# A change to a kernel

A Trainium2 kernel in raw Bass. Each change is traced through the code before it is run; then its result is given, and at the end why.

## The inputs

From the reference program:

~~~python
kernel_name = 'mk_adj_resnorm_d4_adj_r2_3e4c7f'
~~~

The reference program's inputs, by name, type and shape:

~~~text
x: float32 [512, 128]
adj: int32 [512, 512]
L0_gnn_edge_table: float32 [262144, 128]
L0_gnn_w_ih: float32 [384, 128]
L0_gnn_w_hh: float32 [384, 128]
L0_gnn_b_ih: float32 [384]
L0_gnn_b_hh: float32 [384]
L1_gnn_Wq: float32 [128, 128]
L1_gnn_Wk: float32 [128, 128]
L1_gnn_Wv: float32 [128, 128]
L1_gnn_W1: float32 [128, 128]
L1_gnn_b1: float32 [128]
L1_gnn_W2: float32 [128, 128]
L1_gnn_b2: float32 [128]
L2_gnn_W: float32 [128, 128]
L2_gnn_a: float32 [256, 1]
L3_gnn_W_l: float32 [128, 128]
L3_gnn_W_r: float32 [128, 128]
L3_gnn_W_v: float32 [128, 128]
L3_gnn_a: float32 [32]
L3_gnn_ln_g: float32 [128]
L3_gnn_ln_b: float32 [128]
~~~

## The kernel

This version passes the check below. Parts that the changes do not touch are left out, as marked.

~~~python
import concourse.bass as bass
from concourse import mybir
from contextlib import ExitStack
def bass_gnn_resnorm_stack(nc, x, x_t, adj, edge_table, w_ih_t, w_hh_t, b_ih, b_hh, wq_t, wk_t, wv_t, w1, b1, w2,
                           b2, w_gat, w_gat_t, a_gat, w_l, w_r, w_v, a_l3, ln_g, ln_b, out):
    fp32, bf16, fp16, i32 = mybir.dt.float32, mybir.dt.bfloat16, mybir.dt.float16, mybir.dt.int32
    ALU = mybir.AluOpType
    ACT = mybir.ActivationFunctionType
    AX = mybir.AxisListType
    P = 128
    N, H = x.shape
    T = N // P
# ... lines 13 to 22 left out
    DMA = 16
# ... lines 24 to 41 left out
    LAST_UNIT = [max(k for k, parts in enumerate(UNITS) for part in parts if part[0] == i) for i in range(T)]
    GROUPS = [[(k, range(c0, c0 + n)) for k, parts in enumerate(UNITS) for (a, b, c0, n) in parts if a == i]
# ... lines 44 to 61 left out
    with ctx:
        def sb(name, shape, dt):
            return ctx.enter_context(nc.sbuf_tensor(name, shape, dt))
# ... lines 65 to 69 left out
        ident = sb("ident", [P, P], fp32)
# ... lines 71 to 74 left out
        ones_row = sb("ones_row", [1, P], fp32)
# ... lines 76 to 82 left out
        mark = sb("mark", [P, 2, 2, 32], bf16)
        A = sb("A", [P, T, N], i32)
        x0 = sb("x0", [P, T, H], fp32)
        gru_bias = sb("gru_bias", [1, 2, 3 * H], fp32)
        bias_row = sb("bias_row", [1, 4 * H], fp32)
        wqkv_t = sb("wqkv_t", [P, 3, H], fp32)
# ... lines 89 to 96 stand in the diff
        wa = sb("wa", [P, 2], fp32)
        w3 = sb("w3", [P, 3, H], fp32)
        a3 = sb("a3", [P, HEADS], fp32)
        a3w = sb("a3w", [P, 2, 32], fp32)
        gb = sb("gb", [P, 2, H], fp32)
        early = sb("early", [P, 2560], fp32)
# ... lines 103 to 139 left out
        cand = sb("cand", [P, T, H], fp32)
        u = sb("u", [P, T, H], fp32)
        xs = [x0] + [sb(f"x{n}", [P, T, H], fp32) for n in (1, 2, 3)]
# ... lines 143 to 148 left out
        vv = sb("vv", [P, T, H], fp32)
        ht = sb("ht", [P, N], fp32)
# ... lines 151 to 153 left out
        rinv = sb("rinv", [P, T], fp32)
        att = A[:, :, :].bitcast(fp32)
# ... lines 156 to 159 left out
        att_t = arena[:, 0:2048].rearrange("p (t j) -> p t j", t=T)
# ... lines 161 to 169 left out
        run_max = att[:, 0, :]
        seg_max = att[:, 1, :]
        prob = (att[:, 2, :], pen1[:, 0, :])
        last_max = (att[:, 3, :], pen1[:, 1, :])
# ... lines 174 to 188 left out
        gen_den = arena[:, 1704:1720]
        gen_inv = arena[:, 1720:1736].rearrange("p (t h) -> p t h", t=T)
        bank = ctx.enter_context(nc.psum_tensor("bank", [P, 8, 512], fp32))
        AGG, ROWS, XROWS, SMALL, GATES, MARKS = 0, (1, 2), (3, 4), 5, (6, 7, 1, 2), (2, 5)
        found = [bank[:, b, 0:CH * 2].rearrange("p (c k) -> p c k", c=CH) for b in ROWS]
        starts = bank[:, SMALL, 80:96].rearrange("p (t b) -> p t b", t=T)
# ... lines 195 to 200 stand in the diff
        PROJ = (4, 5, 6, 7)
        Z, SCORE, VROWS, TURN, V_SUM = (0, 1, 7), (2, 3), (4, 5), 6, 7
        def by_head(rows):
            return rows.rearrange("p s (h d) -> p s h d", d=D + 1)
        part0 = bank[:, 0:2, :].rearrange("p b k -> p (b k)")[:, 0:188 * MOST].rearrange("p (s k) -> p s k", k=188)[:, :, 0:ROW]
        parts = bank[:, 2:8, :].rearrange("p b (s k) -> p (b s) k", k=256)[:, :, 0:ROW]
# ... lines 207 to 211 left out
        def S(name):
            if name not in sems:
                sems[name] = sem(name)
            return sems[name]
# ... lines 216 to 222 left out
        X_GROUPS = ((0, 2), (2, 3), (3, 4))
# ... lines 224 to 226 left out
        def _(sp):
# ... lines 228 to 231 left out
            sp.dma_start(gru_bias[0:1, 1, :], b_ih.rearrange("(o n) -> o n", o=1)).then_inc(S("gru_bias_in"), DMA)
            sp.dma_start(x0_t, x_t).then_inc(S("gru_in"), DMA)
            sp.dma_start(whh, w_hh_t).then_inc(S("gru_in"), DMA)
            sp.dma_start(wih, w_ih_t).then_inc(S("gru_in"), DMA)
            for n, w in enumerate((wq_t, wk_t, wv_t)):
# ... lines 237 to 244 stand in the diff
            sp.dma_start(ag[:, 1:2], a_gat[H:2 * H, :]).then_inc(S("l2_in"), DMA)
            for n, w in enumerate((w_l, w_r, w_v)):
                sp.dma_start(w3[:, n, :], w).then_inc(S("l3_in"), DMA)
            for n, w in enumerate((ln_g, ln_b)):
                sp.dma_start(gb[:, n, :], w.rearrange("(o n) -> o n", o=1).broadcast_to([P, H])).then_inc(S("l3_in"), DMA)
# ... lines 250 to 255 left out
            with sp.If(hard > 0):
                with sp.Fori(0, N) as j:
# ... lines 258 to 261 left out
                    sp.dma_start(gen_x, x[bass.ds(k, 1), :].broadcast_to([P, H])).then_inc(S("gen_x_in"), DMA)
                sp.wait_ge(S("gen_rows_ready"), 1)
                for h in range(HEADS):
                    sp.dma_start(gen_a[:, h * D:(h + 1) * D],
                                 a_l3.rearrange("(o n) -> o n", o=1).broadcast_to([P, D])).then_inc(S("gen_a_in"), DMA)
# ... lines 267 to 269 left out
                with sp.Fori(0, N) as j:
                    k = sp.snap(j + 0)
                    sp.wait_ge(S("gen_r_free"), k + 1)
                    sp.dma_start(gen_row, rv_dram[bass.ds(k, 1), :].broadcast_to([P, 2 * H])).then_inc(S("gen_r_in"), DMA)
                with sp.Fori(0, N) as j:
                    k = sp.snap(j + 0)
                    sp.wait_ge(S("gen_v_free"), k + 1)
                    sp.dma_start(gen_row, rv_dram[bass.ds(k, 1), :].broadcast_to([P, 2 * H])).then_inc(S("gen_v_in"), DMA)
# ... lines 278 to 284 left out
        def _(pool):
# ... lines 286 to 295 left out
            for k, parts in enumerate(UNITS):
# ... lines 297 to 314 left out
                        in_offset=bass.IndirectOffsetOnAxis(ap=edge_at[:, k, c:c + 1], axis=0),
                        bounds_check=t_last, oob_is_err=False).then_inc(
                            S(f"gathered{k}" if k < U - 1 else f"gathered{k}_{c}"), DMA)
            def norm_power(n, a, b):
                pool.wait_ge(S("variance_ready"), n)
# ... lines 320 to 328 stand in the diff
                pool.wait_ge(S("v_taken"), k + 1)
                rows = by_head(vp[:, k * CH:(k + 1) * CH, 0:HW])
                G.tensor_tensor(rows[:, :, :, 0:D], t_edge[:, k, :, :].rearrange("p c (h d) -> p c h d", d=D),
                                rows[:, :, :, D:D + 1].broadcast_to([P, CH, HEADS, D]), ALU.mult).then_inc(S("pool_weighed"), 1)
            for k in range(1, ROUND[1], 2):
                weigh_rows(k)
            for n, (a, b) in enumerate(LAST_NORMS):
                norm_power(1 + 3 * len(X_GROUPS) + n, a, b)
        @block.vector
        def _(dve):
            link = chain(dve, "vector_steps")
# ... lines 340 to 342 left out
            link(V.memset(keep16[:, :], 1.0))
            V.memset(keep16[:, 0::P], 0.0)
            V.memset(ones_row[:, :], 1.0)
# ... lines 346 to 352 left out
            V.tensor_scalar(ident[:, :], iota1[:, :], node1[:, 0:1], None, ALU.is_equal)
            V.tensor_scalar(before16[:, :], iota1[:, :], node1[:, 0:1], None, ALU.is_gt)
            V.tensor_scalar(col_of[:, 0:1], node1[:, :], -1.0, None, ALU.add)
            V.tensor_scalar(row_of[:, 0:1], node1[:, :], -1.0, float(N), ALU.add, ALU.mult)
            link(V.tensor_copy(row_of[:, 1:2], node1[:, :]))
            V.memset(squares[:, 0:1], 0.0).then_inc(S("constants_ready"), 1)
            def count(t, a, b):
                kept = bank[:, KEPT, a * P:b * P] if t else keep16[:, a * P:b * P]
                return V.tensor_tensor_scan(cum[:, t, a * P:b * P], kept, nz[:, t, a * P:b * P], 0.0, ALU.mult, ALU.add)
            def halves(t, a, b):
                V.tensor_scalar(half[:, t, a:b], cum[:, t, (a + 1) * P - 1:b * P:P], 0.5, -0.5, ALU.mult,
                                ALU.add).then_inc(S("cum_ready"), 1)
# ... lines 365 to 367 left out
            def ranks(t):
                dve.wait_ge(S("nz_ready"), t)
                dve.wait_ge(S("kept_ready"), 1)
                link(count(t, 0, T))
                halves(t, 0, T)
            def centres(t, a, b):
# ... lines 374 to 376 left out
                V.scalar_tensor_tensor(centre[:, t, a:b], half[:, t, a:b], 1.0, starts[:, t, a:b], ALU.add,
                                       ALU.add).then_inc(S("centres_ready"), 1)
            def block_ranks(t, a, b):
                for c in range(a, b):
                    V.scalar_tensor_tensor(rank[:, t, c * P:(c + 1) * P], cum[:, t, c * P:(c + 1) * P],
                                           starts[:, t, c:c + 1], nz[:, t, c * P:(c + 1) * P], ALU.add,
                                           ALU.mult).then_inc(S("rank_ready"), 1)
# ... lines 384 to 386 left out
            def row_hots(k):
                for n, (a, b, c0, w) in enumerate(UNITS[k]):
# ... lines 389 to 395 left out
            def edge_list(k):
                dve.wait_ge(S("found_done"), k + 1)
                V.tensor_tensor(edge_at[:, k, :], found[k % 2][:, :, 0], corner[:, k * CH:(k + 1) * CH],
                                ALU.add).then_inc(S("edges_ready"), 1)
            def row_columns(k):
                dve.wait_ge(S("found_done"), k + 1)
                V.tensor_tensor(to_row[:, k, :, :], iota1[:, :].unsqueeze(1).broadcast_to([P, CH, P]),
                                found[k % 2][:, :, 1:2].broadcast_to([P, CH, P]), ALU.is_equal).then_inc(S("to_row_ready"), 1)
            def products(k):
# ... lines 405 to 407 left out
                V.tensor_tensor(t_edge[:, k, :, :], t_edge[:, k, :, :], xrows, ALU.mult).then_inc(S("products_ready"), CH)
            def last_products(c):
# ... lines 410 to 412 left out
                V.tensor_tensor(t_edge[:, k, c, :], t_edge[:, k, c, :], bank[:, XROWS[k % 2], c * H:(c + 1) * H],
                                ALU.mult).then_inc(S("products_ready"), 1)
# ... lines 415 to 420 left out
            def odd_flag():
                dve.wait_ge(S("odd_summed"), T)
                link(V.tensor_reduce(flag[:, 0:1], odd_row[:, :], AX.X, ALU.max))
                link(V.tensor_scalar(flag[:, 1:2], flag[:, 0:1], -N / 4.0, None, ALU.add))
                V.tensor_scalar(odd16[:, :], flag[:, 1:2], 1.0, None, ALU.min).then_inc(S("odd_ready"), 1)
            def control():
                dve.wait_ge(S("odds_done"), 1)
                link(V.tensor_reduce(flag[:, 2:3], totals, AX.X, ALU.max))
                link(V.tensor_tensor(flag[:, 3:4], flag[:, 2:3], odds, ALU.max))
                link(V.tensor_scalar(hard_f[:, :], flag[:, 3:4], 1.0, None, ALU.min))
                V.tensor_copy(ctl[0:1, 0:1], hard_f[0:1, :]).then_inc(S("control_ready"), 1)
                link(V.tensor_scalar(easy[:, :], hard_f[:, :], -1.0, 1.0, ALU.mult, ALU.add))
            def biases():
                dve.wait_ge(S("gru_bias_in"), 2 * DMA)
                V.tensor_tensor(bias_row[0:1, 0:2 * H], gru_bias[0:1, 0, 0:2 * H], gru_bias[0:1, 1, 0:2 * H], ALU.add)
                V.tensor_copy(bias_row[0:1, 2 * H:4 * H], gru_bias[0:1, :, 2 * H:3 * H]).then_inc(S("bias_row_ready"), 1)
            def degrees():
                V.tensor_reduce(deg[:, :], cum[:, :, P - 1::P], AX.X, ALU.add).then_inc(S("deg_ready"), 1)
            def marks():
                for m, sign in enumerate((1.0, -1.0)):
                    for g in range(2):
                        V.tensor_scalar(mark[:, m, g, g * HEADS:(g + 1) * HEADS],
                                        node1[:, 0:1].broadcast_to([P, HEADS]), sign, None,
                                        ALU.mult).then_inc(S("marks_ready"), 1)
# ... lines 445 to 447 left out
            def empty_rows():
                dve.wait_ge(S("deg_ready"), 1)
                link(V.tensor_scalar(empty[:, :], deg[:, :], 0.5, None, ALU.is_lt))
                for t in range(T):
                    V.tensor_scalar(empty_diag[:, t, :], ident[:, :], empty[:, t:t + 1], None,
                                    ALU.mult).then_inc(S("empty_ready"), 1)
            def general_sums(hard):
                with dve.If(hard > 0):
# ... lines 456 to 458 left out
                    with dve.Fori(0, N) as j:
                        k = dve.snap(j + 0)
                        V.tensor_scalar(gen_val, A[:, :, bass.ds(k, 1)].rearrange("p t o -> p (t o)"), 1.0, None,
                                        ALU.mult).then_inc(S("gen_steps"), 1)
# ... lines 463 to 465 left out
                        for t in range(T):
                            V.scalar_tensor_tensor(gen_p[:, t, :], gen_t[:, t, :], gen_val[:, t:t + 1], gen_x, ALU.mult,
                                                   ALU.mult).then_inc(S("gen_steps"), 1)
                        dve.wait_ge(S("gen_steps"), k * 6 + 6)
                        V.tensor_tensor(gen_acc, gen_acc, gen_p, ALU.add).then_inc(S("gen_steps"), 1)
# ... lines 471 to 478 left out
            def take_sums(t):
                dve.wait_ge(S("agg_done"), t + 1)
                V.scalar_tensor_tensor(agg_t[:, t * P:(t + 1) * P], bank[:, AGG, t * P:(t + 1) * P], easy[:, 0:1],
                                       agg_gen[:, t * P:(t + 1) * P], ALU.mult, ALU.add).then_inc(S("agg_taken"), 1)
            def cuts(m):
# ... lines 484 to 486 left out
                V.tensor_scalar(cut[:, m, 1:N], cut[:, m, 1:N], FAR, None, ALU.mult).then_inc(S("cut_ready"), 1)
            def candidate(t):
# ... lines 489 to 491 left out
                V.scalar_tensor_tensor(cand[:, t, :], cand[:, t, :], 0.5, bank[:, g, 3 * H:4 * H], ALU.mult,
                                       ALU.add).then_inc(S("cand_arg"), 1)
# ... lines 494 to 496 left out
            def tile_stats(n, t):
                dve.wait_ge(S("u_ready"), (n - 1) * T + t + 1)
                V.bn_stats(stats[:, t, :], u[:, t, :]).then_inc(S("stats_done"), 1)
            def state(t):
                dve.wait_ge(S("cand_tanh"), t + 1)
                link(V.tensor_tensor(cand[:, t, :], cand[:, t, :], rz[:, t, H:2 * H], ALU.mult))
                V.scalar_tensor_tensor(u[:, t, :], u[:, t, :], 0.5, cand[:, t, :], ALU.mult,
                                       ALU.add).then_inc(S("u_ready"), 1)
            link(first_nz(0, 1))
            link(count(0, 0, 1))
# ... lines 507 to 511 left out
            link(first_nz(1, T))
            link(count(0, 1, 2))
            row_hots(0)
            link(count(0, 2, T))
# ... lines 516 to 562 left out
            def variance(n, a, b):
                for t in range(a, b):
                    dve.wait_ge(S("stats_done"), (n - 1) * T + t + 1)
                    last = V.bn_aggr(mv[:, t, :], stats[:, t, :])
                link(last)
                V.tensor_scalar(var_eps[:, a:b], mv[:, a:b, 1], LN_EPS, None, ALU.add).then_inc(S("variance_ready"), 1)
            def normalise(dst, power, a, b):
                dve.wait_ge(S("rstd_ready"), power)
                for t in range(a, b):
                    V.tensor_scalar(dst[:, t, :], u[:, t, :], mv[:, t, 0:1], rstd[:, t:t + 1], ALU.subtract,
                                    ALU.mult).then_inc(S("x_ready"), 1)
# ... lines 574 to 580 left out
            tile_stats(1, 0)
# ... lines 582 to 587 left out
            tile_stats(1, 1)
            products(U - 2)
            variance(1, 0, 2)
# ... lines 591 to 599 left out
            tile_stats(1, 2)
            variance(1, 2, 3)
            normalise(xs[1], 1, 0, 2)
            normalise(xs[1], 2, 2, 3)
# ... lines 604 to 606 left out
            tile_stats(1, 3)
            variance(1, 3, 4)
            normalise(xs[1], 3, 3, 4)
            def copy_att(layer, t):
                dve.wait_ge(S(f"att_t_done{layer}"), t + 1)
                V.tensor_copy(att_t[:, :, t * P:(t + 1) * P],
                              bank[:, t % 2, :].rearrange("p (a b) -> p a b", a=T)).then_inc(S(f"att_t_v{layer}"), 1)
            dve.wait_ge(S("pen_ready"), 2 * T)
            def mask1(t):
                dve.wait_ge(S("scores1"), t + 1)
# ... lines 617 to 636 stand in the diff
                    residual(t)
                    tile_stats(n, t)
                variance(n, 0, 2)
                residual(2)
                tile_stats(n, 2)
                normalise(xs[n], first, 0, 2)
                variance(n, 2, 3)
                residual(3)
                tile_stats(n, 3)
# ... lines 646 to 652 stand in the diff
                link(V.scalar_tensor_tensor(leak[:, t, :], bank[:, S2, :], s1[:, t:t + 1], low[:, :], ALU.add, ALU.min))
                V.tensor_tensor_reduce(out=att[:, t, :], in0=leak[:, t, :], in1=pen2[:, t, :], scale=1.0,
                                       scalar=3.0e38, op0=ALU.add, op1=ALU.min,
                                       accum_out=negmax[:, t:t + 1]).then_inc(S("masked2"), 1)
            def residual2(t):
                dve.wait_ge(S("exp2"), t + 1)
                link(V.reciprocal(rinv[:, t:t + 1], sums[:, t:t + 1]))
                dve.wait_ge(S("l2_out"), t + 1)
                V.scalar_tensor_tensor(u[:, t, :], bank[:, OUT2[t], 0:H], rinv[:, t:t + 1], xs[2][:, t, :], ALU.mult,
                                       ALU.add).then_inc(S("u_ready"), 1)
            for t in range(T):
                mask2(t)
            copy_att(2, 2)
            norm_of_layer(3, residual2)
# ... lines 667 to 684 left out
            def general_attention():
                step = S("gen_steps3")
                heads = "p t (h d) -> p t h d"
                with dve.If(hard > 0):
                    dve.wait_ge(S("parts_ready"), T)
                    V.tensor_tensor(rest[:, :, :], rest[:, :, :], pieces[:, 0, :, :], ALU.add).then_inc(step, 1)
# ... lines 691 to 695 left out
                    with dve.Fori(0, N) as j:
# ... lines 697 to 700 left out
                        V.tensor_scalar(gen_pen, gen_nz, 1.0, L3_MASK, ALU.subtract, ALU.mult).then_inc(step, 1)
                        dve.wait_ge(S("gen_r_in"), k * DMA + DMA)
                        V.tensor_tensor(gen_z, rest[:, :, 0:H], gen_row[:, 0:H].unsqueeze(1).broadcast_to([P, T, H]),
                                        ALU.add).then_inc(step, 1)
                        dve.wait_ge(step, k * 8 + 5)
                        V.scalar_tensor_tensor(gen_z, gen_z, ALPHA, gen_z, ALU.mult, ALU.max).then_inc(step, 1)
                        dve.wait_ge(step, k * 8 + 6)
                        V.tensor_tensor(gen_z, gen_z, gen_a.unsqueeze(1).broadcast_to([P, T, H]),
                                        ALU.mult).then_inc(step, 1)
                        dve.wait_ge(step, k * 8 + 7)
                        V.tensor_reduce(gen_s, gen_z.rearrange(heads, d=D), AX.X, ALU.add).then_inc(step, 1)
                        dve.wait_ge(step, k * 8 + 8)
                        V.tensor_tensor(gen_s, gen_s, gen_nz.unsqueeze(2).broadcast_to([P, T, HEADS]),
                                        ALU.mult).then_inc(step, 1)
                        dve.wait_ge(step, k * 8 + 9)
                        V.tensor_tensor(gen_e[:, :, bass.ds(k, 1)].rearrange("p (t h) o -> p t (h o)", t=T), gen_s,
                                        gen_pen.unsqueeze(2).broadcast_to([P, T, HEADS]), ALU.add).then_inc(step, 1)
# ... lines 718 to 722 left out
                    with dve.Fori(0, N) as j:
                        k = dve.snap(j + 0)
                        V.tensor_scalar(gen_s.rearrange("p t h -> p (t h)"),
                                        gen_e[:, :, bass.ds(k, 1)].rearrange("p g o -> p (g o)"), 1.0, None,
                                        ALU.mult).then_inc(step, 1)
                        dve.wait_ge(step, k * 6 + (8 * N + 3))
                        dve.wait_ge(S("gen_v_in"), k * DMA + DMA)
                        for t in range(T):
                            V.tensor_tensor(gen_z[:, t, :].rearrange("p (h d) -> p h d", d=D),
                                            gen_row[:, H:2 * H].rearrange("p (h d) -> p h d", d=D),
                                            gen_s[:, t, :].unsqueeze(2).broadcast_to([P, HEADS, D]),
                                            ALU.mult).then_inc(step, 1)
                        dve.wait_ge(step, k * 6 + (8 * N + 7))
                        V.tensor_tensor(gen_sum, gen_sum, gen_z, ALU.add).then_inc(step, 1)
# ... lines 737 to 741 left out
                    V.tensor_copy(empty_diag[:, :, :], ident[:, :].unsqueeze(1).broadcast_to([P, T, P]))
                    for t in range(T):
                        V.tensor_tensor(gen_rows[:, t, :].rearrange("p (h d) -> p h d", d=D),
                                        gen_sum[:, t, :].rearrange("p (h d) -> p h d", d=D),
                                        gen_inv[:, t, :].unsqueeze(2).broadcast_to([P, HEADS, D]),
                                        ALU.mult).then_inc(S("gen_done"), 1)
# ... lines 748 to 751 left out
            def forward(m):
                dve.wait_ge(S("scored"), ROUND[m + 1])
                link(V.tensor_tensor_scan(run_max, cut[:, m, 0:N], bank[:, SCORE[m], :], FAR, ALU.add, ALU.max))
            def backward(m):
                link(V.tensor_tensor_scan(seg_max[:, ::-1], cut[:, m, 1:N + 1][:, ::-1], run_max[:, ::-1], FAR, ALU.add,
# ... lines 757 to 759 left out
            def last_maxima(m):
                V.scalar_tensor_tensor(last_max[m], cut[:, m, 1:N + 1], 0.0, seg_max, ALU.is_lt,
                                       ALU.mult).then_inc(S("last_ready"), 1)
# ... lines 763 to 769 left out
            def weigh_rows(k):
# ... lines 771 to 774 left out
                V.tensor_tensor(rows[:, :, :, 0:D], t_edge[:, k, :, :].rearrange("p c (h d) -> p c h d", d=D),
                                rows[:, :, :, D:D + 1].broadcast_to([P, CH, HEADS, D]), ALU.mult).then_inc(S("weighed"), 1)
            def take_all_rows():
                dve.wait_ge(S("v_summed"), 1)
                V.tensor_tensor(by_head(all_rows[:, :, 0:HW])[:, :, :, 0:D],
                                bank[:, V_SUM, 0:H].rearrange("p (h d) -> p h d", d=D).unsqueeze(1).broadcast_to(
                                    [P, T, HEADS, D]), gen_rows[:, :, :].rearrange("p t (h d) -> p t h d", d=D),
                                ALU.add).then_inc(S("all_rows_ready"), 1)
# ... lines 783 to 797 left out
            def result(m):
                a, b, part = sets[m]
                rows = weighed[m][:, :, :]
                groups = split(rows, m)
# ... lines 802 to 810 left out
                V.tensor_tensor(u[:, a:b, :].rearrange("p t (h d) -> p t h d", h=HEADS), total[:, :, :, 0:D],
                                rinv3[:, a:b, :].unsqueeze(3).broadcast_to([P, b - a, HEADS, D]),
                                ALU.mult).then_inc(S("u_ready"), b - a)
            norms = [0]
            def spread(m):
# ... lines 816 to 822 left out
                V.tensor_scalar(var_eps[:, a:b], mv[:, a:b, 1], LN_EPS, None, ALU.add).then_inc(S("variance_ready"), 1)
# ... lines 824 to 838 left out
            def last_norm(m, power):
                dve.wait_ge(S("rstd_ready"), power)
                for t in range(*sets[m][0:2]):
                    V.tensor_scalar(u[:, t, :], u[:, t, :], mv[:, t, 0:1], rstd[:, t:t + 1], ALU.subtract,
                                    ALU.mult).then_inc(S("out_ready"), 1)
# ... lines 844 to 881 left out
        def _(act):
            Sc = nc.scalar
            def take_signs(t):
                act.wait_ge(S(f"adj_in{t}"), DMA)
                Sc.activation(nz[:, t, :], A[:, t, :], ACT.Sign).then_inc(S("signs_ready"), 1)
            def take_ones(t):
                act.wait_ge(S("signs_ready"), t)
                Sc.activation(nz[:, t, :], nz[:, t, :], ACT.Abs).then_inc(S("nz_ready"), 1)
# ... lines 890 to 892 left out
            def nearness(k):
                for (a, b, c0, w) in UNITS[k]:
# ... lines 895 to 898 left out
                    Sc.activation(near[:, k % 3, c0 * P:(c0 + w) * P], place[:, at:at + w * P], ACT.Abs,
                                  bias=centre[:, a, b:b + 1], scale=-1.0).then_inc(S("near_ready"), 1)
            def x_part(n):
# ... lines 902 to 905 left out
                Sc.copy(xp[:, n, :, :], x0[:, :, :] if n == 0 else x_rest).then_inc(S("x_part_ready"), 1)
            def odd_rows():
                for t in range(T):
                    if t:
                        act.wait_ge(S("odd_summed"), t)
                    Sc.activation(squares[:, :], A[:, t, :], ACT.Square, bias=half_neg[:, 0:1],
                                  accum_out=odd_row[:, t:t + 1]).then_inc(S("odd_summed"), 1)
            def gate_tanh(t):
                act.wait_ge(S("gates_ready"), t + 1)
                Sc.activation(rz[:, t, :], bank[:, GATES[t], 0:2 * H], ACT.Tanh, scale=0.5).then_inc(S("rz_tanh"), 1)
            def cand_tanh(t):
                act.wait_ge(S("cand_arg"), t + 1)
                Sc.activation(cand[:, t, :], cand[:, t, :], ACT.Tanh).then_inc(S("cand_tanh"), 1)
            def penalty1(t):
                Sc.activation(pen1[:, t, :], A[:, t, :], ACT.Sign, bias=half_neg[:, 0:1],
                              scale=1.0).then_inc(S("mask_signs"), 1)
                act.wait_ge(S("mask_signs"), t + 1)
                Sc.activation(pen1[:, t, :], pen1[:, t, :], ACT.Copy, bias=0.5 * L1_MASK,
                              scale=-0.5 * L1_MASK).then_inc(S("pen_ready"), 1)
            def penalty2(t):
                act.wait_ge(S("pen_ready"), t + 1)
                Sc.mul(pen2[:, t, :], pen1[:, t, :], L2_MASK / L1_MASK).then_inc(S("pen_ready"), 1)
# ... lines 928 to 944 left out
            Sc.copy(w_qk[:, :], bank[:, GATES[1], 128:128 + H])
            Sc.copy(w_v1[:, :], bank[:, GATES[1], 256:256 + H])
            Sc.mul(wa[:, 0:1], bank[:, GATES[1], 384:385], ALPHA - 1.0)
            Sc.mul(wa[:, 1:2], bank[:, GATES[1], 385:386], -1.0).then_inc(S("weights_ready"), 1)
            act.wait_ge(S("weights_ready"), 1)
            Sc.activation(a2rep[:, :], zeros[:, 0:P], ACT.Identity, bias=wa[:, 1:2]).then_inc(S("a2_ready"), 1)
# ... lines 951 to 954 left out
            def take_marks(m):
                act.wait_ge(S("rows_marked"), m + 1)
                Sc.copy(row_mark[:, m, :], bank[:, MARKS[m], :]).then_inc(S("marked"), 1)
# ... lines 958 to 966 left out
            def take_xt(n, g):
                a, b = X_GROUPS[g]
                act.wait_ge(S("xt_done"), len(X_GROUPS) * (n - 1) + g + 1)
                Sc.copy(xt[:, a * P:b * P], bank[:, X_T[n][g], a * P:b * P]).then_inc(S("xt_ready"), 1)
# ... lines 971 to 977 left out
            hard = act.value_load(ctl[0:1, 0:1], min_val=0, max_val=1)
            def copy_att(layer, t):
                act.wait_ge(S(f"att_t_done{layer}"), t + 1)
                Sc.copy(att_t[:, :, t * P:(t + 1) * P],
                        bank[:, t % 2, :].rearrange("p (a b) -> p a b", a=T)).then_inc(S(f"att_t_a{layer}"), 1)
# ... lines 983 to 1014 stand in the diff
                act.wait_ge(S("s2_done"), n)
                Sc.mul(low[:, a * P:b * P], bank[:, S2, a * P:b * P], ALPHA).then_inc(S("low_ready"), 1)
            take_xt(2, 0)
            take_low(1, 0, 2)
            take_xt(2, 1)
# ... lines 1020 to 1022 left out
            Sc.copy(vv[:, :, :], bank[:, WH, :].rearrange("p (t h) -> p t h", t=T)).then_inc(S("wh_copied"), 1)
            exp_att(2, 0)
            exp_att(2, 1)
            copy_att(2, 0)
            exp_att(2, 2)
            copy_att(2, 1)
            exp_att(2, 3)
            copy_att(2, 3)
            def first_part(t):
                act.wait_ge(S("proj_done"), t + 1)
                Sc.copy(pieces[:, 0, t, :], bank[:, PROJ[t], 0:3 * H]).then_inc(S("part0"), 1)
            def second_part(t):
                act.wait_ge(S("rest_ready"), t + 1)
                Sc.copy(pieces[:, 1, t, :], rest[:, t, :]).then_inc(S("part1"), 1)
            def leak_half(k):
# ... lines 1038 to 1042 left out
                Sc.mul(leak6[:, (k + 3) % 6, :], bank[:, Z[k % len(Z)], :], ALPHA).then_inc(S("leak_half"), 1)
# ... lines 1044 to 1055 left out
            with act.If(hard > 0):
                act.wait_ge(S("gen_max_ready"), 1)
                for g in range(T * HEADS):
                    Sc.activation(gen_e[:, g, :], gen_e[:, g, :], ACT.Exp, bias=gen_max[:, g:g + 1],
# ... lines 1060 to 1063 left out
            def take_v(k):
                act.wait_ge(S("v_rows_done"), k + 1)
                Sc.copy(t_edge[:, k, :, :], bank[:, VROWS[k % 2], :].rearrange("p (c h) -> p c h", c=CH)).then_inc(
                    S("v_taken"), 1)
            def to_prob(m):
                act.wait_ge(S("less_max"), m + 1)
                Sc.activation(prob[m], prob[m], ACT.Exp).then_inc(S("prob_ready"), 1)
            def take_max(m):
                act.wait_ge(S("max_turned"), m + 1)
                for g, n in seats(m):
                    k = ROUND[m] + 4 * g
                    Sc.copy(vp[:, k * CH:(k + n) * CH, HW:ROW].rearrange("p (q c) h -> p c q h", c=CH),
# ... lines 1076 to 1091 left out
            def seg_weights(m):
                act.wait_ge(S("far_ready"), m + 1)
                Sc.activation(seg_w[m][:, :, :], seg_pen[m][:, :, :], ACT.Exp).then_inc(S("seg_exp"), 1)
# ... lines 1095 to 1099 left out
        def _(pe):
            MM = nc.tensor.matmul
            pe.wait_ge(S("constants_ready"), 1)
            def keep_warm(count, b):
                for _ in range(count):
                    MM(bank[:, b, :], ones16[:, :], keep16[:, :], start=True, stop=True)
            keep_warm(1, 7)
            def tile_starts(t, a, b):
# ... lines 1108 to 1110 left out
                MM(starts[:, t, a:b], before16[:, :], cum[:, t, (a + 1) * P - 1:b * P:P], start=True, stop=False,
                   skip_group_check=True)
                MM(starts[:, t, a:b], ones16[0:1, :], shift16[0:1, t, a:b], start=False, stop=True,
                   skip_group_check=True).then_inc(S("starts_ready"), 1)
            def ranks(k):
# ... lines 1116 to 1119 left out
                for (a, b, c0, w) in UNITS[k]:
                    pe.wait_ge(S("rank_ready"), a * T + b + 1)
                    last = MM(bank[:, ROWS[k % 2], c0 * P:(c0 + w) * P], rank[:, a, b * P:(b + 1) * P],
                              hot_row[:, k, c0 * P:(c0 + w) * P], start=True, stop=True)
                last.then_inc(S("ranks_done"), 1)
            def find(k):
                pe.wait_ge(S("hot_col_ready"), k + 1)
                for c in range(CH):
                    MM(found[k % 2][:, c, :], hot_row[:, k, c * P:(c + 1) * P], row_of[:, :], start=True, stop=False,
                       skip_group_check=True)
                    last = MM(found[k % 2][:, c, :], hot_col[:, k, c * P:(c + 1) * P], col_of[:, :], start=False, stop=True,
                              skip_group_check=True)
# ... lines 1132 to 1142 left out
            def sum_rows(k):
# ... lines 1144 to 1146 left out
                for c, (a, b) in enumerate(tiles_of(k)):
                    pe.wait_ge(S("products_ready"), k * CH + (CH if k < U - 1 else c + 1))
                    last = MM(bank[:, AGG, a * P:(a + 1) * P], t_edge[:, k, c, :], to_row[:, k, c, :], start=False,
                              stop=False, skip_group_check=True)
                if k in LAST_UNIT:
                    last.then_inc(S("agg_done"), 1)
            def hidden_gates(t):
# ... lines 1154 to 1162 left out
                MM(bank[:, g, :], ones_row[0:1, :], bias_row[0:1, :], start=True, stop=False, skip_group_check=True)
                MM(bank[:, g, 0:3 * H], x0_t[:, t * P:(t + 1) * P], whh, start=False, stop=False,
                   skip_group_check=True)
            def gates(t):
                g = GATES[t]
                pe.wait_ge(S("agg_taken"), t + 1)
                MM(bank[:, g, 0:2 * H], agg_t[:, t * P:(t + 1) * P], wih[:, 0:2 * H], start=False, stop=False,
                   skip_group_check=True)
                MM(bank[:, g, 3 * H:4 * H], agg_t[:, t * P:(t + 1) * P], wih[:, 2 * H:3 * H], start=False, stop=True,
                   skip_group_check=True).then_inc(S("gates_ready"), 1)
            def weight_products():
                pe.wait_ge(S("l1_in"), 7 * DMA)
                MM(bank[:, GATES[1], 128:128 + H], wqkv_t[:, 0, :], wqkv_t[:, 1, :], start=True, stop=True)
                MM(bank[:, GATES[1], 256:256 + H], wqkv_t[:, 2, :], w12[:, 0, :], start=True, stop=True)
                pe.wait_ge(S("l2_in"), 4 * DMA)
                MM(bank[:, GATES[1], 384:386], wg_t[:, :], ag[:, :], start=True, stop=True).then_inc(S("weights_done"), 1)
            def control():
                pe.wait_ge(S("rooms_ready"), T * T)
                pe.wait_ge(S("rank_ready"), T * T)
                MM(totals, ones16[:, :], cum.rearrange("p t j -> p (t j)")[:, P - 1::P], start=True, stop=False,
                   skip_group_check=True)
                MM(totals, ones16[0:1, :], room16[0:1, :], start=False, stop=True, skip_group_check=True)
                pe.wait_ge(S("odd_ready"), 1)
                MM(odds, ones16[:, :], odd16[:, :], start=True, stop=True).then_inc(S("odds_done"), 1)
            def mark_rows(m):
                pe.wait_ge(S("marks_ready"), 4)
                pe.wait_ge(S("to_row_ready"), U)
                MM(bank[:, MARKS[m], :], ones16[:, :], zero16[:, :], start=True, stop=False, skip_group_check=True)
                for k in range(ROUND[m], ROUND[m + 1]):
                    _, q, g = seat(k)
                    for n, (a, b, c0, w) in enumerate(UNITS[k]):
                        last = MM(bank[q:q + 32, MARKS[m], c0 * P:(c0 + w) * P], mark[:, n % 2, g, :],
                                  hot_row[:, k, c0 * P:(c0 + w) * P], start=False, stop=False, skip_group_check=True)
# ... lines 1196 to 1198 left out
            keep_warm(2, 7)
            ranks(0)
            MM(bank[:, KEPT, :], ones16[0:1, :], keep16[0:1, :], start=True, stop=True).then_inc(S("kept_ready"), 1)
            find(0)
            tile_starts(0, 1, T)
            MM(bank[:, AGG, :], ones16[:, :], zero16[:, :], start=True, stop=False, skip_group_check=True)
            ranks(1)
            find(1)
            for k in range(2, U):
# ... lines 1208 to 1213 left out
                if k <= LAG + 1:
                    keep_warm(FILL // 3, 7)
# ... lines 1216 to 1230 left out
            with pe.If(hard > 0):
                pe.wait_ge(S("gen_acc_ready"), 1)
                pe.wait_ge(S("marked"), 1)
                for t in range(T):
                    last = nc.tensor.transpose(bank[:, ROWS[1], t * P:(t + 1) * P], gen_acc[:, t, :], ident[:, :])
# ... lines 1236 to 1249 left out
            keep_warm(2 * FILL // 3, SMALL)
            sum_rows(U - 2)
            gates(2)
            keep_warm(FILL // 3, SMALL)
            sum_rows(U - 1)
            gates(3)
            def transpose_x(n, g):
                for t in range(*X_GROUPS[g]):
                    pe.wait_ge(S("x_ready"), (n - 1) * T + t + 1)
                    last = nc.tensor.transpose(bank[:, X_T[n][g], t * P:(t + 1) * P], xs[n][:, t, :], ident[:, :])
                last.then_inc(S("xt_done"), 1)
            def xt_taken(n, g):
                pe.wait_ge(S("xt_ready"), len(X_GROUPS) * (n - 1) + g + 1)
# ... lines 1263 to 1276 stand in the diff
            def node_rows(b, w, t):
                return MM(bank[:, b, t * H:(t + 1) * H], xt[:, t * P:(t + 1) * P], w, start=True, stop=True,
                          skip_group_check=True)
            def scores1(t, a, b):
                return MM(bank[:, 4 + t, a * P:b * P], qt[:, t * P:(t + 1) * P], xt[:, a * P:b * P], start=True, stop=True,
                          skip_group_check=True)
# ... lines 1283 to 1290 left out
            last.then_inc(S("v_done"), 1)
            pe.wait_ge(S("q_copied"), 1)
            scores1(0, 0, 3)
            scores1(1, 0, 3)
            transpose_x(1, 2)
            scores1(2, 0, 3)
            xt_taken(1, 2)
# ... lines 1298 to 1303 stand in the diff
            scores1(3, 0, 4).then_inc(S("scores1"), 1)
# ... lines 1305 to 1338 stand in the diff
            def columns2(n, a, b):
                if n:
                    pe.wait_ge(S("low_ready"), n)
                MM(bank[:, S2, a * P:b * P], a2rep[:, :], xt[:, a * P:b * P], start=True, stop=True,
                   skip_group_check=True).then_inc(S("s2_done"), 1)
            def row_part2(t):
                MM(s1[:, t:t + 1], xt[:, t * P:(t + 1) * P], wa[:, 0:1], start=True, stop=True,
                   skip_group_check=True).then_inc(S("s1_done"), 1)
            keep_warm(4, WH)
            transpose_x(2, 0)
            keep_warm(2, WH)
# ... lines 1350 to 1364 left out
            def aggregate2(t):
                att_copied(2, t)
                for j in range(T):
                    last = MM(bank[:, OUT2[t], 0:H], att_t[:, j, t * P:(t + 1) * P], vv[:, j, :], start=(j == 0),
                              stop=(j == T - 1), skip_group_check=True)
                last.then_inc(S("l2_out"), 1)
            keep_warm(8, 7)
            pe.wait_ge(S("wh_copied"), 1)
            transpose_att(2, "exp2", 0)
            keep_warm(2, 7)
# ... lines 1375 to 1381 left out
            def project(t):
                MM(bank[:, PROJ[t], 0:3 * H], xt[:, t * P:(t + 1) * P], w3[:, :, :].rearrange("p a h -> p (a h)"),
# ... lines 1384 to 1395 left out
            def pairs(k):
# ... lines 1397 to 1401 left out
                for (a, b, c0, w) in UNITS[k]:
                    for side, tile, hot in ((0, a, hot_row), (H, b, hot_col)):
                        for part in range(3):
                            last = MM(bank[:, Z[k % len(Z)], c0 * P:(c0 + w) * P], pieces[:, part, tile, side:side + H],
# ... lines 1406 to 1408 left out
            def scores(first, end):
                pe.wait_ge(S("leaky_ready"), end)
                for k in range(first, end):
                    m, q, g = seat(k)
                    MM(bank[q:q + 32, SCORE[m], :], a3w[:, g, :], leak6[:, (k + 3) % 6, :], start=(g == 0), stop=False,
                       skip_group_check=True).then_inc(S("scored"), 1)
            def v_rows(k):
                if k >= 2:
                    pe.wait_ge(S("v_taken"), k - 1)
                for c, (a, b) in enumerate(tiles_of(k)):
                    for part in range(3):
                        last = MM(bank[:, VROWS[k % 2], c * H:(c + 1) * H], hot_col[:, k, c * P:(c + 1) * P],
                                  pieces[:, part, b, 2 * H:3 * H], start=(part == 0), stop=(part == 2))
                last.then_inc(S("v_rows_done"), 1)
            def partials(t, groups):
                part = partial(t)
                for n in groups:
# ... lines 1426 to 1431 left out
                    for c in chunks:
                        last = MM(part[:, n, 0:ROW], to_row[:, k, c, :], vp[:, k * CH + c, :], start=(c == chunks[0]),
                                  stop=(c == chunks[-1] and n > 0), skip_group_check=True)
                    if n == 0:
                        pe.wait_ge(S("empty_ready"), T)
                        pe.wait_ge(S("all_rows_ready"), 1)
                        MM(part[:, 0, 0:ROW], empty_diag[:, t, :], all_rows[:, t, :], start=False, stop=True,
                           skip_group_check=True).then_inc(S("partial_done"), 1)
            def turn_weights(m):
# ... lines 1441 to 1443 left out
                for c in range(CH):
                    last = nc.tensor.transpose(bank[:, TURN, c * P:(c + 1) * P], prob[m][:, c * P:(c + 1) * P], ident[:, :])
# ... lines 1446 to 1521 left out
~~~

## The check

Each version is built for the chip and then run in the instruction-level simulator with its race detector on. The run must end, and the outputs must be finite and agree with the reference within bounds. A version can fail by a data race, a semaphore race, a deadlock, NaN or inf, wrong values, a read of memory that it has not written, or a refusal by the build. The simulator fills memory that was never written with NaN and refuses most reads of bytes that still belong to an earlier tile. The race detector takes semaphore waits and drains, with what follows from them, as order. Queue order serves between TensorE's matmuls and transposes, except in the row-tile case below; on another engine it does not order a compute instruction's write after an earlier compute instruction's read, whatever the distance. It also counts as data races, when nothing orders them, two engines on one PSUM bank and 32-partition quadrant, reads included; two matmuls from different row tiles of one tiling mode into one bank and quadrant; and two Pool instructions in which different Q7 cores both read or both write the same 16 partitions, the cores being counted from each operand's start partition. A wait on an engine's compute instruction covers its earlier compute instructions. Most reads of SBUF or PSUM bytes last written under another tensor's name are refused, padding included.

## Change 1, to the kernel above

~~~diff
--- before.py
+++ after.py
@@ -89,8 +89,7 @@
         w12 = sb("w12", [P, 2, H], fp32)
         w_qk = sb("w_qk", [P, H], fp32)
         w_v1 = sb("w_v1", [P, H], fp32)
-        b1c = sb("b1c", [P, 1], fp32)
-        b2r = sb("b2r", [1, H], fp32)
+        b12 = sb("b12", [P, 2, H], fp32)
         wg = sb("wg", [P, H], fp32)
         wg_t = sb("wg_t", [P, H], fp32)
         ag = sb("ag", [P, 2], fp32)
@@ -195,6 +194,7 @@
         totals = bank[:, SMALL, 96:112]
         odds = bank[:, SMALL, 112:113]
         X_T = (None, (3, 7, 3), (2, 3, 2), (3, 0, 1))
+        T1, OUT1 = (0, 1, 4, 5), (6, 7, 0, 4)
         S1, S2, WH, OUT2 = 3, 5, 1, (4, 6, 7, 2)
         s1 = bank[:, S1, 0:T]
         KEPT = GATES[0]
@@ -237,8 +237,8 @@
                 sp.dma_start(wqkv_t[:, n, :], w).then_inc(S("l1_in"), DMA)
             for n, w in enumerate((w1, w2)):
                 sp.dma_start(w12[:, n, :], w).then_inc(S("l1_in"), DMA)
-            sp.dma_start(b1c[:, :], b1.rearrange("(n o) -> n o", o=1)).then_inc(S("l1_in"), DMA)
-            sp.dma_start(b2r[:, :], b2.rearrange("(o n) -> o n", o=1)).then_inc(S("l1_in"), DMA)
+            for n, w in enumerate((b1, b2)):
+                sp.dma_start(b12[:, n, :], w.rearrange("(o n) -> o n", o=1).broadcast_to([P, H])).then_inc(S("l1_in"), DMA)
             sp.dma_start(wg[:, :], w_gat).then_inc(S("l2_in"), DMA)
             sp.dma_start(wg_t[:, :], w_gat_t).then_inc(S("l2_in"), DMA)
             sp.dma_start(ag[:, 0:1], a_gat[0:H, :]).then_inc(S("l2_in"), DMA)
@@ -320,9 +320,11 @@
                 G.tensor_tensor(rstd[:, a:b], var_eps[:, a:b], half_neg[:, a:b],
                                 ALU.pow).then_inc(S("rstd_ready"), 1)
             pool.wait_ge(S("constants_ready"), 1)
+            def layer_powers(layer, groups):
+                for n in groups:
+                    norm_power(1 + len(X_GROUPS) * layer + n, *X_GROUPS[n])
             for layer in range(3):
-                for n, (a, b) in enumerate(X_GROUPS):
-                    norm_power(1 + len(X_GROUPS) * layer + n, a, b)
+                layer_powers(layer, range(3))
             def weigh_rows(k):
                 m, _, g = seat(k)
                 pool.wait_ge(S("prob_taken"), sum(len(seats(r)) for r in range(m)) + g + 1)
@@ -617,20 +619,44 @@
                 V.tensor_tensor_reduce(out=att[:, t, :], in0=bank[:, 4 + t, :], in1=pen1[:, t, :], scale=1.0,
                                        scalar=3.0e38, op0=ALU.add, op1=ALU.min,
                                        accum_out=negmax[:, t:t + 1]).then_inc(S("masked1"), 1)
-            def scale_att(t):
+            def v_rows1(n, a, b):
+                dve.wait_ge(S("l1_in"), 7 * DMA)
+                dve.wait_ge(S("v_done"), n)
+                V.tensor_tensor(vv[:, a:b, :], bank[:, 1, a * H:b * H].rearrange("p (t h) -> p t h", t=b - a),
+                                b12[:, 0, :].unsqueeze(1).broadcast_to([P, b - a, H]), ALU.add).then_inc(S("v_copied"), 1)
+            def copy_att1(t):
+                dve.wait_ge(S("att_t_done1"), t + 1)
+                V.tensor_copy(att_t[:, :, t * P:(t + 1) * P],
+                              bank[:, T1[t], :].rearrange("p (a b) -> p a b", a=T)).then_inc(S("att_t_v1"), 1)
+            def scale_out(t):
                 dve.wait_ge(S("exp1"), t + 1)
                 link(V.reciprocal(rinv[:, t:t + 1], sums[:, t:t + 1]))
-                V.tensor_scalar(att[:, t, :], att[:, t, :], rinv[:, t:t + 1], None, ALU.mult).then_inc(S("scaled1"), 1)
-            def residual1(t):
                 dve.wait_ge(S("l1_out"), t + 1)
-                V.scalar_tensor_tensor(u[:, t, :], bank[:, 4 + t, 0:H], 0.0, xs[1][:, t, :], ALU.max,
+                link(V.scalar_tensor_tensor(cand[:, t, :], bank[:, OUT1[t], 0:H], rinv[:, t:t + 1], b12[:, 1, :],
+                                            ALU.mult, ALU.add))
+                V.scalar_tensor_tensor(u[:, t, :], cand[:, t, :], 0.0, xs[1][:, t, :], ALU.max,
                                        ALU.add).then_inc(S("u_ready"), 1)
-            mask1(0)
-            for t in range(1, T):
+            v_rows1(1, 0, 3)
+            for t in range(3):
                 mask1(t)
-                scale_att(t - 1)
-            scale_att(T - 1)
-            copy_att(1, 2)
+            v_rows1(2, 3, 4)
+            mask1(3)
+            for t in range(3):
+                copy_att1(t)
+            scale_out(0)
+            scale_out(1)
+            tile_stats(2, 0)
+            scale_out(2)
+            tile_stats(2, 1)
+            variance(2, 0, 2)
+            scale_out(3)
+            tile_stats(2, 2)
+            variance(2, 2, 3)
+            normalise(xs[2], 4, 0, 2)
+            tile_stats(2, 3)
+            variance(2, 3, 4)
+            normalise(xs[2], 5, 2, 3)
+            normalise(xs[2], 6, 3, 4)
             def norm_of_layer(n, residual):
                 first = 1 + len(X_GROUPS) * (n - 1)
                 for t in range(2):
@@ -646,7 +672,6 @@
                 variance(n, 3, 4)
                 normalise(xs[n], first + 1, 2, 3)
                 normalise(xs[n], first + 2, 3, 4)
-            norm_of_layer(2, residual1)
             def mask2(t):
                 dve.wait_ge(S("low_ready"), 2)
                 dve.wait_ge(S("s1_done"), T)
@@ -983,32 +1008,23 @@
             def take_q(n, a, b):
                 act.wait_ge(S("q_done"), n)
                 Sc.mul(qt[:, a * P:b * P], bank[:, 0, a * P:b * P], -1.0).then_inc(S("q_copied"), 1)
-            def take_rows(name, n, a, b):
-                act.wait_ge(S(f"{name}_done"), n)
-                Sc.copy(vv[:, a:b, :], bank[:, 1, a * H:b * H].rearrange("p (t h) -> p t h", t=b - a)).then_inc(
-                    S(f"{name}_copied"), 1)
             take_q(1, 0, 3)
-            take_rows("v", 1, 0, 3)
             take_xt(1, 2)
             take_q(2, 3, 4)
-            take_rows("v", 2, 3, 4)
             def exp_att(layer, t):
                 act.wait_ge(S(f"masked{layer}"), t + 1)
                 Sc.activation(att[:, t, :], att[:, t, :], ACT.Exp, bias=negmax[:, t:t + 1], scale=-1.0,
                               accum_out=sums[:, t:t + 1]).then_inc(S(f"exp{layer}"), 1)
             def hidden(t):
                 act.wait_ge(S("h_done"), t + 1)
-                Sc.activation(ht[:, t * P:(t + 1) * P], bank[:, 2 + t % 2, 0:P], ACT.Relu,
-                              bias=b1c[:, 0:1]).then_inc(S("h_ready"), 1)
-            exp_att(1, 0)
-            exp_att(1, 1)
-            copy_att(1, 0)
-            exp_att(1, 2)
-            copy_att(1, 1)
-            exp_att(1, 3)
+                Sc.activation(ht[:, t * P:(t + 1) * P], bank[:, 2 + t % 2, 0:P], ACT.Relu).then_inc(S("h_ready"), 1)
+            for t in range(T):
+                exp_att(1, t)
             hidden(0)
+            act.wait_ge(S("att_t_done1"), 4)
+            Sc.copy(att_t[:, :, 3 * P:4 * P],
+                    bank[:, T1[3], :].rearrange("p (a b) -> p a b", a=T)).then_inc(S("att_t_a1"), 1)
             hidden(1)
-            copy_att(1, 3)
             hidden(2)
             hidden(3)
             def take_low(n, a, b):
@@ -1263,14 +1279,18 @@
             def transpose_att(layer, ready, t):
                 pe.wait_ge(S(ready), t + 1)
                 for j in range(T):
-                    last = nc.tensor.transpose(bank[:, t % 2, j * P:(j + 1) * P], att[:, t, j * P:(j + 1) * P],
-                                               ident[:, :])
+                    last = nc.tensor.transpose(bank[:, T1[t] if layer == 1 else t % 2, j * P:(j + 1) * P],
+                                               att[:, t, j * P:(j + 1) * P], ident[:, :])
                 last.then_inc(S(f"att_t_done{layer}"), 1)
             def att_copied(layer, t):
-                if t == 2:
-                    pe.wait_ge(S(f"att_t_v{layer}"), 1)
+                if layer == 1 and t < 3:
+                    pe.wait_ge(S("att_t_v1"), t + 1)
+                elif layer == 1:
+                    pe.wait_ge(S("att_t_a1"), 1)
+                elif t == 2:
+                    pe.wait_ge(S("att_t_v2"), 1)
                 else:
-                    pe.wait_ge(S(f"att_t_a{layer}"), (1, 2, None, 3)[t])
+                    pe.wait_ge(S("att_t_a2"), (1, 2, None, 3)[t])
             def queries(a, b):
                 MM(bank[:, 0, a * P:b * P], w_qk[:, :], xt[:, a * P:b * P], start=True, stop=True,
                    skip_group_check=True).then_inc(S("q_done"), 1)
@@ -1298,6 +1318,7 @@
             scores1(0, 3, 4).then_inc(S("scores1"), 1)
             queries(3, 4)
             scores1(1, 3, 4).then_inc(S("scores1"), 1)
+            pe.wait_ge(S("v_copied"), 1)
             node_rows(1, w_v1[:, :], 3).then_inc(S("v_done"), 1)
             scores1(2, 3, 4).then_inc(S("scores1"), 1)
             pe.wait_ge(S("q_copied"), 2)
@@ -1305,34 +1326,30 @@
             def hidden(t):
                 att_copied(1, t)
                 for j in range(T):
+                    if t >= 2 and j == 0:
+                        pe.wait_ge(S("h_ready"), t - 1)
                     last = MM(bank[:, 2 + t % 2, 0:P], vv[:, j, :], att_t[:, j, t * P:(t + 1) * P], start=(j == 0),
                               stop=(j == T - 1))
                 last.then_inc(S("h_done"), 1)
-            def second_bias(t):
-                pe.wait_ge(S("masked1"), t + 1)
-                MM(bank[:, 4 + t, 0:H], ones_row[0:1, :], b2r[0:1, :], start=True, stop=False, skip_group_check=True)
             def second_layer(t):
                 pe.wait_ge(S("h_ready"), t + 1)
-                MM(bank[:, 4 + t, 0:H], ht[:, t * P:(t + 1) * P], w12[:, 1, :], start=False,
-                   stop=True, skip_group_check=True).then_inc(S("l1_out"), 1)
-            second_bias(0)
-            second_bias(1)
+                pe.wait_ge(S("masked1"), T)
+                MM(bank[:, OUT1[t], 0:H], ht[:, t * P:(t + 1) * P], w12[:, 1, :], start=True,
+                   stop=True).then_inc(S("l1_out"), 1)
+            keep_warm(1, 2)
+            transpose_att(1, "exp1", 0)
             pe.wait_ge(S("v_copied"), 2)
-            keep_warm(1, 2)
-            transpose_att(1, "scaled1", 0)
-            second_bias(2)
-            keep_warm(1, 2)
-            transpose_att(1, "scaled1", 1)
-            second_bias(3)
-            keep_warm(1, 2)
+            keep_warm(2, 2)
+            transpose_att(1, "exp1", 1)
+            keep_warm(2, 2)
+            transpose_att(1, "exp1", 2)
             hidden(0)
+            transpose_att(1, "exp1", 3)
             hidden(1)
-            transpose_att(1, "scaled1", 2)
+            hidden(2)
             second_layer(0)
-            transpose_att(1, "scaled1", 3)
-            hidden(2)
+            hidden(3)
             second_layer(1)
-            hidden(3)
             second_layer(2)
             second_layer(3)
             pe.wait_ge(S("a2_ready"), 1)
~~~

### Trace

1. The hunks in order.
   - SBUF: `b1c` and `b2r` become `b12` [P, 2, H].
   - PSUM constants: `T1 = (0, 1, 4, 5)` and `OUT1 = (6, 7, 0, 4)` are added.
   - SP: two broadcast DMAs into `b12` on `l1_in`.
   - Pool: `layer_powers` wraps the same loop.
   - DVE: new `v_rows1` (bank 1 to `vv`), `copy_att1` (banks 0, 1, 4 to `att_t`) and `scale_out` (banks 6, 7, 0, 4, `cand`, `u`). Layer 1's norm sequence is unrolled.
   - DVE: `norm_of_layer(2, residual1)` is removed.
   - ACT: `take_rows` and the relu bias go. Four exps run first, and one copy reads bank 5.
   - PE: transposes go to `T1`, `att_copied` is rewritten, a `v_copied` wait is added, `hidden` gains `h_ready` waits, `second_layer` writes `OUT1` and the bias matmuls go.

2. Does the algebra hold? The weights are now unnormalised exps p_j with sum s. `vv` holds v_j + b1, so `hidden` forms sum p_j(v_j + b1) = s(h + b1). Here s is positive, since the row minimum of `att` gives exp(0) = 1. Relu commutes with a positive factor, so `ht` is s·relu(h + b1). `scale_out` multiplies the second product by `rinv` = 1/s and adds `b12[:, 1, :]`. It then takes the max with 0 and adds `xs[1]`. This equals the old expression apart from rounding.

3. Are the `b12` bytes written before they are read? `l1_in` collects 3 + 2 + 2 = 7 DMAs, and `dve.wait_ge(S("l1_in"), 7 * DMA)` needs all of them, so intermediate counts do no harm. The broadcast source has the form already used for `gb`, and a repeated source is legal. Growth is at most about 1 KiB per partition. The remaining allocations are left out, so no total is formed.

4. Are the new operands legal? `v_rows1` takes one PSUM input and one SBUF broadcast. With a=0, b=3 the shapes are [128, 3, 128] on both sides; with a=3, b=4 they are [128, 1, 128]. `scale_out` reads one PSUM tensor, an SBUF pointer scalar and an SBUF tensor. The Trainium skill's PSUM page allows VectorE at most one PSUM tensor input and excepts pointer scalars. All SBUF operands start at partition 0. `ht` and `w12` feed a [128, 128] matmul within one bank.

5. Bank 1 at the values: could PE write row block 3 while DVE reads blocks 0 to 2? PE waits `v_copied` ≥ 1 before `node_rows(1, w_v1[:, :], 3)`, and DVE's first increment follows `v_rows1(1, 0, 3)`. The second part waits `v_done` 2. PE then waits `v_copied` 2 before `transpose_att(1, "exp1", 1)` overwrites bank 1, and before any hidden product reads `vv`. Closed.

6. Could that wait deadlock? `v_rows1(1, ...)` needs `v_done` 1, issued before the scores, and `pen_ready` 2T, already required there. No penalty call is printed between `take_q(1, 0, 3)` and the old exps, so the penalties do not sit behind the waited work. DVE then runs `mask1(0..2)` (`scores1` 1 to 3), `v_rows1(2, 3, 4)` and `mask1(3)`. PE issues score increments 1 and 2, waits `v_copied` 1, and then issues `v_done` 2 and score increments 3 and 4. Nothing there waits on a later mask.

7. Transpose destinations.
   - Bank 0 held queries; `q_copied` ≥ 2 precedes `scores1(3, 0, 4)`, so ACT has finished.
   - Bank 4 held scores 0; `exp1` ≥ 3 implies `masked1` ≥ 3, so `mask1(0)` has read it.
   - Bank 5 held scores 1; `exp1` ≥ 4 covers that read.
   - The earlier `keep_warm(1, 2)` loses its mask waits. Bank 2's previous gate readers precede `u_ready`, the first normalisation and `x_ready` 4, which `transpose_x(1, 2)` awaited.

8. Hidden banks alternate 2, 3, 2, 3. `hidden(0)` needs `att_t_v1` 1; `hidden(1)` needs 2. `hidden(2)` needs 3 and `h_ready` ≥ 1, so ACT has drained bank 2. `hidden(3)` needs `att_t_a1` 1 and `h_ready` ≥ 2, so bank 3 is drained.

9. Is there a cycle between ACT's late copy and PE? ACT finishes four exps, then `hidden(0)` waits `h_done` 1. PE reaches that after transposes 0 to 2, and DVE's `copy_att1(0)` needs only `att_t_done1` 1 after `mask1(3)`. PE then issues transpose 3 with `exp1` 4 already met. ACT passes `att_t_done1` ≥ 4, copies bank 5 and goes on to `hidden(1)`. PE's `hidden(1)` and `hidden(2)` do not need that copy; `hidden(3)` does, and ACT by then depends only on work PE has issued. The chain ends.

10. Output banks.
    - Banks 6 and 7 held scores 2 and 3; `pe.wait_ge(S("masked1"), T)` covers both.
    - Bank 0 held transpose 0; its copy was awaited in `hidden(0)`.
    - Bank 4 held transpose 2; `hidden(2)` awaited `att_t_v1` 3.
    - DVE reads of 6, 7, 0 and 4 each wait `l1_out` t+1, so no bank is shared with a write in progress.

11. DVE hazards in `scale_out`. `reciprocal` and the `cand` write are both linked before their readers. Old `u` reads belong to the first normalisation, whose `x_ready` led through PE to `scores1`, which DVE awaited; writing `u` is ordered after them. The same chain covers `mv` and old `cand`.

12. Norm counts. Layer 0 leaves `u_ready` at 4, and `scale_out(0..3)` give 5 to 8. `tile_stats(2, t)` waits 5 + t, each after its producer in program order. `variance(2, 0, 2)` waits `stats_done` 5 and 6 and makes `variance_ready` 4. The later ones make 5 and 6, each after `tile_stats` 2 and 3. Pool computes 1 + 3·1 + n = 4, 5, 6, matching `normalise` powers 4, 5, 6. Pool's write of `rstd` follows `variance_ready`, which covers the older DVE reads.

13. What follows layer 1? `keep_warm(4, WH)` writes bank 1, whose reader `copy_att1(1)` was awaited. `transpose_x(2, 0)` writes bank 2 after `h_ready` 4. It also needs `x_ready` 6, which comes from a normalise issued after `scale_out(3)`, so every DVE read of banks 6, 7, 0 and 4 is finished. `S2 = 5` is free because `hidden(3)` awaited ACT's bank 5 copy. Layer 2's `vv` write by ACT follows later PE work that awaited `v_copied` 2 and read the old `vv`.

14. Do the layer 2 counters survive? `copy_att(2, ...)` on ACT still gives `att_t_a2` 1, 2, 3, and DVE gives `att_t_v2` 1, matching the `att_copied` branches. `att_t_v1` comes only from DVE and `att_t_a1` only from ACT, so no wait mixes increments. Nothing printed still waits on `scaled1` or uses `take_rows`, `b1c` or `b2r`; the omitted lines cannot be checked for them.

15. Weighing it up: no fault appears in banks, counts, waits or algebra. The riskiest new access is `second_layer(3)` writing bank 4, which carried scores 0 and then transpose 2. It is closed by `pe.wait_ge(S("att_t_v1"), t + 1)` at t = 2 in `hidden(2)`. Remaining risk lies in unprinted lines. The forecast is a pass.

Verdict before the run: it passes the check (chance of passing: 89 in 100).

### Result

The version passed the check. It also gave the right result on a Trainium2 chip.

## Why change 1 passed

A near version failed with a data race:

~~~text
PsumBankConflict: PSUM bank conflict (core 0): PE WRITE(bank) and the earlier DVE READ(bank) both use PSUM bank 1, partitions 0-31, and nothing orders them: the earlier instruction is DVE instruction #183 and engine PE is only synchronized with DVE instructions through #182.
Prior Instruction I-718 : DVE TensorTensor wait:S[v_done]>=1 out=[dt.float32@vv_set:[[512, 128], [1, 384]]] in=[dt.float32@bank_set+512:[[4096, 128], [1, 384]], dt.float32@b12_set:[[256, 128], [0, 3], [1, 128]]] op=AluOpType.add  update:S[v_copied]++1
[cut]
~~~

From that version to this one:

~~~diff
--- before.py
+++ after.py
@@ -1319,4 +1319,5 @@
             queries(3, 4)
             scores1(1, 3, 4).then_inc(S("scores1"), 1)
+            pe.wait_ge(S("v_copied"), 1)
             node_rows(1, w_v1[:, :], 3).then_inc(S("v_done"), 1)
             scores1(2, 3, 4).then_inc(S("scores1"), 1)
@@ -1326,4 +1327,6 @@
                 att_copied(1, t)
                 for j in range(T):
+                    if t >= 2 and j == 0:
+                        pe.wait_ge(S("h_ready"), t - 1)
                     last = MM(bank[:, 2 + t % 2, 0:P], vv[:, j, :], att_t[:, j, t * P:(t + 1) * P], start=(j == 0),
                               stop=(j == T - 1))
~~~

Bank 1 is the weak point. DVE's `v_rows1(1, 0, 3)` reads columns 0 to 383 of it, where ACT's `take_rows` read it before. PE's `node_rows(1, w_v1[:, :], 3)` writes columns 384 to 511 of the same bank. Disjoint columns do not help: the Trainium skill's PSUM page, like the stated check, forbids two engines at once in one bank and quadrant.

The added `pe.wait_ge(S("v_copied"), 1)` stands before that matmul and is met only by the increment of `v_rows1(1, 0, 3)`. The near version lacks it. Its message names DVE #183, the add that reads [1, 384] from bank 1 and updates `v_copied`, and says that PE is synchronized only through #182. The PE instruction is not printed; likely it is `node_rows` for tile 3, the next bank 1 write, issued before PE's later wait for `v_copied` 2.

The second hunk adds `pe.wait_ge(S("h_ready"), t - 1)` before `hidden(2)` and `hidden(3)` reuse banks 2 and 3, which ACT's relu reads. That wait's absence by itself was not run. The other reuses close too: `masked1` at T guards banks 6 and 7, and `att_t_v1` at 3 precedes `second_layer(3)` in bank 4.

The trace in hindsight. The forecast was right. Step 5 decided it: `v_copied` 1 orders DVE's bank 1 read before PE's row block 3, the very place where the near version failed. Step 8 closed banks 2 and 3 by `h_ready` 1 and 2, and step 10 closed 6, 7, 0 and 4. Steps 3, 6 and 14 met left-out lines: the SBUF total, where the penalties are issued, and other uses of removed names. The pass settles those for the build and the simulator. The chip's right result was a separate run.

To carry over. When a PSUM read moves from one engine to another, check that the next matmul into that bank is ordered after the new reader, by a wait on its semaphore or a wait that implies it, even if it writes other columns.
